# A change to a kernel

A Trainium2 kernel in raw Bass. Each change is traced through the code before it is run; then its result is given, and at the end why.

## The inputs

The reference program's inputs, by name, type and shape:

~~~text
x: float32 [128, 64, 128]
ctx_1024: float32 [128, 64, 128]
mask_BxS2_if0: int32 [128, 64]
mask_1x1xSxS2_if1: int32 [1, 1, 64, 64]
L0_attn_Wq: float32 [128, 128]
L0_attn_bq: float32 [128]
L0_attn_Wk: float32 [128, 128]
L0_attn_bk: float32 [128]
L0_attn_Wv: float32 [128, 128]
L0_attn_bv: float32 [128]
L0_attn_dist_emb: float32 [255, 8]
L0_attn_Wo: float32 [128, 128]
L0_attn_bo: float32 [128]
L0_attn_ln_gamma: float32 [128]
L0_attn_ln_beta: float32 [128]
L0_xattn_Wk: float32 [128, 128]
L0_xattn_bk: float32 [128]
L0_xattn_Wv: float32 [128, 128]
L0_xattn_bv: float32 [128]
L0_xattn_Wq: float32 [128, 128]
L0_xattn_bq: float32 [128]
L0_xattn_Woff: float32 [80, 128]
L0_xattn_boff: float32 [80]
L0_xattn_Wo: float32 [128, 128]
L0_xattn_bo: float32 [128]
L0_ffn_w1: float32 [8, 128, 64]
L0_ffn_b1: float32 [8, 64]
L0_ffn_w2: float32 [8, 64, 128]
L0_ffn_b2: float32 [8, 128]
L0_ffn_centroids: float32 [8, 128]
L0_ffn_w_route: float32 [8, 128]
L1_attn_Wq: float32 [256, 128]
L1_attn_Wkv_down: float32 [64, 128]
L1_attn_Wk_up: float32 [256, 64]
L1_attn_Wv_up: float32 [256, 64]
L1_attn_Wo: float32 [128, 256]
L1_xattn_Wq: float32 [128, 128]
L1_xattn_bq: float32 [128]
L1_xattn_Wk: float32 [128, 128]
L1_xattn_bk: float32 [128]
L1_xattn_Wv: float32 [128, 128]
L1_xattn_bv: float32 [128]
L1_xattn_Wo: float32 [128, 128]
L1_xattn_bo: float32 [128]
L1_ffn_gate_W: float32 [128, 8]
L1_ffn_gate_b: float32 [8]
L1_ffn_expert_W: float32 [8, 128, 128]
L1_ffn_expert_b: float32 [8, 128]
~~~

## The kernel

This version passes the check below. Parts that the changes do not touch are left out, as marked.

~~~python
from contextlib import ExitStack
import concourse.bass as bass
from concourse import mybir
F32 = mybir.dt.float32
F16 = mybir.dt.float16
BF16 = mybir.dt.bfloat16
I32 = mybir.dt.int32
ALU = mybir.AluOpType
ACT = mybir.ActivationFunctionType
AX = mybir.AxisListType.X
B, S, D = 128, 64, 128
P = 128
TILES = B * S // P
G = 2
PHASE = {"a0": 0, "g0": 1, "f0": 2, "a1": 2, "a2": 3, "f1": 3}
# ... lines 16 to 18 left out
H16, D8 = 16, 8
H8, D32 = 8, 32
NK = 5
HP = H16 // 2
NS = HP * NK * 2
# ... lines 24 to 26 left out
R8 = float(D8) ** -0.5
R32 = float(D32) ** -0.5
NEG = -1e9 * float(D8) ** 0.5
EPS_LN = 1e-5
QT = 4
M_SLOTS = 4
UNITS = 512
# ... lines 34 to 46 stand in the diff
    "f0_gates": 1, "f0_gatesT": 1, "f0_gated": 1,
    "f1_xT": 1, "f1_shifted": 1, "f1_exp": 1, "f1_p": 1, "f1_rank": 1,
})
for _n in ("a0i", "a0", "g0", "f0", "a1", "a2", "f1"):
    SIGNALS.update({f"{_n}_var": 1, f"{_n}_rstd": 1})
SIGNALS["out_x"] = 1
def psum_plan():
    plan = {"M": {}, "S": {}}
    for stage, g in ORDER:
        for kind, name in STAGE_USES.get(stage, ()):
            d = plan[kind]
            n = M_SLOTS if kind == "M" else 2
            before = list(d)[len(d) - n] if len(d) >= n else None
            d[(name, g)] = (len(d) % n, len(d) // n, before)
    return plan
def slots(stage):
    p = PHASE[stage[:2]]
    return range(p * G, (p + 1) * G)
# ... lines 65 to 71 stand in the diff
     ("f1_A", 2), ("f1_B", 4), ("f1_B2", 4), ("f1_C", 9), ("f1_D", 3), ("f1_E", 2)],
]
def interleave(chains):
    at = []
    for p, chain in enumerate(chains):
        total, done = sum(w for _, w in chain), 0
        for stage, w in chain:
            at.append((done / total, p, stage))
            done += w
    return [stage for _, _, stage in sorted(at)]
ORDER = [(stage, g) for stage in interleave(CHAINS) for g in slots(stage)]
STAGE_USES = {}
for _l in ("a0", "a1", "a2"):
# ... lines 85 to 94 left out
STAGE_USES["a1_L"] = [("M", "a1_lat")]
STAGE_USES.update({
    "g0_A": [("M", "g0_xT")],
    "g0_B": [("M", "g0_q"), ("M", "g0_kv")],
    "g0_C": [("M", "g0_off")],
    "g0_D": [("M", "g0_idxT")],
    "g0_E0": [("M", f"g0_eq{n}") for n in range(5)],
# ... lines 102 to 108 stand in the diff
    "f0_C": [("M", "f0_gT")],
    "f0_D": [("M", "f0_gb")],
    "f0_E": [("M", "f0_o")],
    "f1_A": [("M", "f1_xT")],
    "f1_B": [("M", "f1_gs")],
    "f1_C": [("S", "f1_y"), ("M", "f1_gT")],
    "f1_D": [("M", "f1_b")],
})
READ_BY = {"a0_scores": "a0_summed", "a1_scores": "a1_shifted", "a2_scores": "a2_shifted", "a1_lat": "a1_latent",
           "g0_xT": "g0_cT", "g0_q": "g0_qtok", "g0_kv": "g0_kv", "g0_off": "g0_pos", "g0_idxT": "g0_idxT",
           "f0_xT": "f0_xT", "f0_lg": "f0_logits", "f0_h": "f0_h", "f0_gT": "f0_gatesT", "f0_gb": "f0_gated",
           "f1_xT": "f1_xT", "f1_gs": "f1_scored", "f1_y": "f1_mixed", "f1_gT": "f1_gatesT", "f1_b": "f1_biased", "a0_xT": "a0_xT", "a1_xT": "a1_xT", "a2_xT": "a2_cT"}
for _l in ("a0", "a1", "a2"):
    READ_BY.update({f"{_l}_qk": f"{_l}_qk", f"{_l}_v": f"{_l}_v", f"{_l}_pT0": f"{_l}_probsT0", f"{_l}_pT1": f"{_l}_probsT1",
# ... lines 123 to 132 stand in the diff
    u = ap.unsqueeze(axis)
    shape = list(u.shape)
    shape[axis] = n
    return u.broadcast_to(shape)
def decoder_kernel(nc, A, out):
    tok = lambda a: a.rearrange("b s d -> (b s) d").rearrange("(t p) d -> t p d", p=P)
    x_t, ctx_t, out_t = tok(A["x"]), tok(A["ctx"]), tok(out)
    rel = nc.dram_tensor("rel_scores", [B, S, H16, S], F32, kind="Internal").ap()
    rel_t = rel.rearrange("b l h r -> (b l) (h r)").rearrange("(t p) n -> t p n", p=P)
    with ExitStack() as ctx:
        def sb(name, shape, dt=F32, c=ctx):
            return c.enter_context(nc.sbuf_tensor(name, shape, dt))
        def sem(name):
            return ctx.enter_context(nc.semaphore(name))
        psS = ctx.enter_context(nc.psum_tensor("psS", [P, 2, 2 * UNITS], F32))
        psM = ctx.enter_context(nc.psum_tensor("psM", [P, M_SLOTS, UNITS], F32))
        loaded_weights = sem("loaded_weights")
        prepared = sem("prepared")
        x4_loaded = sem("x4_loaded")
        rel_stored = sem("rel_stored")
        x_loaded = sem("x_loaded")
        c_loaded = {p: sem(f"c_loaded{p}") for p in (1, 3)}
        out_stored = sem("out_stored")
        sig = {n: sem(n) for n in SIGNALS}
        m_full = [sem(f"m_full{i}") for i in range(M_SLOTS)]
        s_full = [sem(f"s_full{i}") for i in range(2)]
        dve_step = sem("dve_step")
        rel_loaded = [sem(f"rel_loaded{g}") for g in range(G)]
        pool_step = sem("pool_step")
        turn_sems = range(sig[next(iter(SIGNALS))].num, pool_step.num + 1)
        W = {}
        for name, a in A.items():
            if name in ("x", "ctx") or name.startswith("rel_") or name.startswith("bc_"):
                continue
            W[name] = sb("w_" + name, list(a.shape), a.dtype)
        for name, a in A.items():
# ... lines 169 to 177 left out
        bqm = {l: sb(f"{l}_bqm", [P, 4]) for l in ("a0", "a2")}
# ... lines 179 to 181 left out
        with ExitStack() as c0:
# ... lines 183 to 189 left out
            with nc.Block() as block:
                @block.sync
                def _(sp):
                    sp.sem_inc(rel_stored, 1)
                    sp.sem_inc(out_stored, 1)
                    for name, w in W.items():
# ... lines 196 to 202 left out
                        else:
                            sp.dma_start(w[:], a).then_inc(loaded_weights, 16)
                    sp.dma_start(emb[:, 0, :], A["rel_fwd"]).then_inc(loaded_weights, 16)
                    sp.dma_start(emb[:, 1, :], A["rel_rev"]).then_inc(loaded_weights, 16)
                    sp.dma_start(m2[S:P, :], A["mask_ss"]).then_inc(loaded_weights, 16)
                @block.vector
                def _(dve):
                    steps = [0]
                    def link(ins):
                        steps[0] += 1
                        ins.then_inc(dve_step, 1)
                        dve.wait_ge(dve_step, steps[0])
# ... lines 215 to 225 left out
                    for p in range(2):
                        dve.tensor_scalar(lsel[:, p, :], W["seq_of_tile"][:, p * TILES:(p + 1) * TILES], lrow[:, 1:2],
                                          None, ALU.mult).then_inc(prepared, 1)
# ... lines 229 to 236 left out
                    dve.tensor_scalar(cn[:, :], W["centroids"][:, :], css[:, 2:3], None, ALU.mult).then_inc(prepared, 1)
# ... lines 238 to 256 left out
        with ExitStack() as c1:
            q_all = sb("q_all", [P, B * S], c=c1)
            k_all = sb("k_all", [P, B * S], c=c1)
            with ExitStack() as c2:
                x4 = sb("x_quad", [P, QT, D], c=c2)
                xT4 = sb("xT_quad", [P, QT * P], c=c2)
                with nc.Fori(0, TILES // QT) as it:
                    with nc.Block() as block:
                        @block.sync
                        def _(sp):
                            sp.dma_start(x4[:, :, :], x_t[bass.ds(it * QT, QT)].rearrange("g p d -> p g d")).then_inc(
                                x4_loaded, 16)
                        @block.tensor
                        def _(pe):
                            pe.wait_ge(x4_loaded, it * 16 + 16)
# ... lines 272 to 274 left out
                            pe.wait_ge(sig["a0_xT"], 1)
# ... lines 276 to 278 left out
                        def _(act):
                            act.wait_ge(m_full[0], 1)
                            act.copy(xT4[:, :], psM[:, 0, :]).then_inc(sig["a0_xT"], 1)
# ... lines 282 to 290 left out
            with ExitStack() as c2:
# ... lines 292 to 295 left out
                CH = 4
# ... lines 297 to 299 left out
                with nc.Fori(0, HP // 2) as it:
                    with nc.Block() as block:
# ... lines 302 to 324 left out
                        def _(act):
                            act.wait_ge(rel_stored, it * (16 * NCH) + 1)
                            for j in range(2):
                                for c in range(NCH):
                                    n = j * NCH + c
                                    act.wait_ge(k_full, n + 1)
                                    src = banks[n % 4].rearrange("p (r h l) -> p r h l", h=2, l=S)
# ... lines 332 to 335 left out
                        def _(dve):
                            for j in range(2):
                                for way in range(2):
                                    for h in range(2):
                                        dve.tensor_scalar(epair[:, j, way, h, :], emb[:, way, :],
                                                          W["head16"][:, bass.ds(it * 4 + (2 * j + h), 1)], None,
                                                          ALU.mult).then_inc(pair_ready, 1)
                            for j in range(2):
                                dve.wait_ge(k_free, (j + 1) * NCH)
                                for c in range(NCH):
                                    n = j * NCH + c
                                    dve.wait_ge(q_full, n + 1)
                                    part = rbuf[j][:, c * CH:(c + 1) * CH, :, :].rearrange("p l h r -> p (l h r)")
                                    dve.tensor_tensor(part, banks[4 + n % 4], part, ALU.add).then_inc(q_free, 1)
                        @block.sync
                        def _(sp):
                            for j in range(2):
                                for c in range(NCH // 2):
                                    sp.wait_ge(q_free, j * NCH + 2 * c + 2)
# ... lines 355 to 363 left out
        x_in = gs("x_in", [P, D], (0,))
        c_in = gs("c_in", [P, D], (1, 3))
# ... lines 366 to 379 left out
        small = gs("small", [P, 3, NS], (1, 2, 3))
# ... lines 381 to 390 left out
        kbd = [None if g // G == 1 else work[g][:, 0:1024].rearrange("p (t b h r) -> p t b h r", t=2, b=2, h=4) if g // G == 2
# ... lines 392 to 398 left out
        q_tok = hbuf
        dist = gs("dist", [P, 2, NS], (1,))
        hat = gs("hat", [P, HP * NK, 2, 2], (1,))
# ... lines 402 to 404 left out
        onehot = view(low, (1,), lambda w: w[:, :].bitcast(BF16).rearrange("p (n q) -> p n q", q=P))
        kv = view(low, (1,), lambda w: w[:, 0:UNITS])
        kvc = view(low, (1,), lambda w: w[:, UNITS:1280].bitcast(BF16).rearrange("p (c n) -> p c n", c=3))
        bigp = view(low, (1,), lambda w: w[:, :])
        table = gs("table", [P, 3, 2, UNITS], (1,), BF16)
        wts = view(mix, (1,), lambda w: w[:, 2 * P:2 * P + 2 * NS])
        lc = gs("lc", [P, 3], (1,))
        samp = gs("samp", [P, 2 * HP * NK, 32], (1,))
        def after(eng, name, g, k=None):
            per = SIGNALS[name]
            k = per if k is None else k
            g = g % G
            first = IN_FIRST_HALF.get(name, per)
            eng.wait_ge(sig[name], g * first + k if k <= first else G * first + g * (per - first) + k - first)
# ... lines 419 to 425 left out
        def fullM(eng, name, g):
            s, n, _ = plan["M"][(name, g)]
            eng.wait_ge(m_full[s], n + 1)
            return psM[:, s, :]
# ... lines 430 to 448 left out
        def tile(turn, g):
            return bass.ds(((turn + (PAIRS - g // G)) % PAIRS) * G + g % G, 1)
        all_rel = 16 * (S // 8) * HP + 1
        with nc.Block() as block:
# ... lines 453 to 470 left out
            def _(pool):
                pool.wait_ge(rel_stored, all_rel)
                for g in slots("g0"):
                    pool.memset(table[g][:], 0.0).then_inc(pool_step, 1)
            @block.sync
            def _(sp):
                sp.wait_ge(rel_stored, all_rel)
                for g in slots("a0"):
                    sp.dma_start(x_in[g][:, :], x_t[g]).then_inc(x_loaded, 16)
                for l in ("g0", "a2"):
                    p = PHASE[l]
                    for g in slots(l):
                        sp.dma_start(c_in[g][:, :], ctx_t[(PAIRS - p) * G + g % G]).then_inc(c_loaded[p], 16)
        nc.all_engine_barrier(sems_to_clear=turn_sems)
        with nc.Fori(0, TURNS) as it:
            with nc.Block() as block:
                @block.sync
# ... lines 488 to 505 stand in the diff
                        if l in x_ready:
                            after(pe, x_ready[l], g)
                        elif g % G == 0 and l == "a0":
                            pe.wait_ge(x_loaded, (it + 1) * (16 * G))
                        elif g % G == 0 and l in ("g0", "a2"):
                            pe.wait_ge(c_loaded[PHASE[l]], (it + 1) * (16 * G))
                        ps, full = takeM(pe, f"{l}_xT", g)
# ... lines 513 to 516 left out
                    def qk(l, g):
# ... lines 518 to 528 left out
                        else:
                            kin = xT[g][:, :] if l == "a0" else cT[g][:, 0:P]
                            pe.matmul(ps[:, 0:P], W[f"{l}_wq"][:, :], xT[g][:, :], start=True, stop=True)
                            mm = pe.matmul(ps[:, P:2 * P], W[f"{l}_wk"][:, :], kin, start=True, stop=True)
                        mm.then_inc(full, 1)
                    def values(l, g):
                        vin, vw, vk = {"a0": (xT, W["a0_wv"], S), "a1": (latT, W["a1_wv"], 2 * S), "a2": (cT, W["a2_wv"], S)}[l]
                        vin = vin[g]
                        ps, full = takeM(pe, f"{l}_v", g)
                        for b in range(2):
                            for p in range(2):
                                mm = pe.matmul(ps[S * p:S * p + S, b * vk:(b + 1) * vk], vin[:, b * S:(b + 1) * S],
                                               vw[:, p * vk:(p + 1) * vk], start=True, stop=True)
                        mm.then_inc(full, 1)
                    def scores(l, g):
                        after(pe, f"{l}_masked", g)
# ... lines 545 to 592 left out
                    def sample_inputs(g):
# ... lines 594 to 616 left out
                    def spread_idx(g, hf):
                        after(pe, "g0_idxT", g)
                        for u in range(5 * hf, 5 * hf + 5):
                            ps, full = takeM(pe, f"g0_eq{u}", g)
                            for i in range(4):
                                half, n = divmod(4 * u + i, 20)
                                mm = pe.matmul(ps[:, i * P:(i + 1) * P], W["spread"][:, n * P:(n + 1) * P],
                                               idxT[g][:, half, :], start=True, stop=True)
# ... lines 625 to 633 stand in the diff
                                for k in range(NK):
                                    for part in range(3):
                                        rhs = table[g][:, part, :, (b * HP + n) * 32:(b * HP + n + 1) * 32].rearrange(
                                            "p h (w d) -> p w h d", d=D8)
                                        mm = pe.matmul(ps[b * S:(b + 1) * S, k * 64:(k + 1) * 64],
                                                       onehot[g][:, (n - 4 * hf) * NK + k, b * S:(b + 1) * S], rhs,
                                                       start=(part == 0), stop=(part == 2))
# ... lines 641 to 650 left out
                    def transpose_gates(g):
                        after(pe, "f0_gates", g)
                        ps, full = takeM(pe, "f0_gT", g)
                        pe.transpose(ps[0:E, 0:P], small[g][:, 0, 0:E], ident[:, :]).then_inc(full, 1)
# ... lines 655 to 678 left out
                    def transpose_gates1(g):
                        after(pe, "f1_gates", g)
                        ps, full = takeM(pe, "f1_gT", g)
                        pe.transpose(ps[0:E, 0:P], small[g][:, 0, 0:E], ident[:, :]).then_inc(full, 1)
# ... lines 683 to 686 left out
                    run = {"g0_B": sample_inputs, "g0_C": offsets, "g0_D": transpose_idx,
                           "g0_E0": lambda g: spread_idx(g, 0), "g0_F0": lambda g: sample(g, 0),
                           "g0_E1": lambda g: spread_idx(g, 1), "g0_F1": lambda g: sample(g, 1),
                           "f0_B": router, "f0_C": transpose_gates, "f0_D": spread_gates, "f0_E": experts_out,
                           "a1_L": latent, "f1_B": scores1,
                           "f1_C": lambda g: (expert_outputs(g), transpose_gates1(g)), "f1_D": expert_bias}
                    for stage, g in ORDER:
                        l, s = stage.split("_")
                        if stage in run:
# ... lines 696 to 702 stand in the diff
                        elif stage in STAGE_USES:
                            {"B": qk, "V": values, "C": scores, "D": transpose_probs, "E": probs_values, "F": transpose_ctx,
                             "G": project}[s](l, g)
                @block.scalar
                def _(act):
                    def copy_xT(l, g):
                        ps = fullM(act, f"{l}_xT", g)
                        ins = act.copy(xT[g][:, :], ps[:, 0:P])
                        ins.then_inc(sig[f"{l}_xT"], 1)
                        if l in ("g0", "a2"):
                            act.copy(cT[g][:, 0:P], ps[:, P:2 * P]).then_inc(sig[f"{l}_cT"], 1)
                    def copy_qk(l, g):
# ... lines 715 to 718 left out
                        else:
                            for c in range(4):
                                act.activation(qm[g][:, c, :], ps[:, 0:P], ACT.Identity, bias=bqm[l][:, c:c + 1],
                                               scale=W["group4"][:, c:c + 1]).then_inc(sig[f"{l}_qk"], 1)
                            act.activation(qk_sb[g][:, 1, :], ps[:, P:2 * P], ACT.Identity,
                                           bias=W[f"{l}_bk"][:, 0:1]).then_inc(sig[f"{l}_qk"], 1)
                    def exponential(l, g):
                        n = heads_of[l][0] * S
                        after(act, f"{l}_shifted", g)
                        act.activation(probs[g][:, 0:n], probs[g][:, 0:n], ACT.Exp,
                                       scale=R32 if l == "a1" else R8).then_inc(sig[f"{l}_probs"], 1)
# ... lines 730 to 735 left out
                    def copy_ctxT(l, g):
                        ps = fullM(act, f"{l}_cT", g)
                        n = 2 if l == "a1" else 1
                        act.copy(attT[g][:, 0:n, :].rearrange("p c q -> p (c q)"), ps[:, 0:n * P]).then_inc(sig[f"{l}_ctxT"], 1)
                    def latent(g):
                        ps = fullM(act, "a1_lat", g)
                        act.copy(latT[g][:, :], ps[0:LAT, 0:P]).then_inc(sig["a1_latent"], 1)
                    def high_parts(g):
                        after(act, "g0_kv", g)
                        act.copy(kvc[g][:, 0, :], kv[g][:, :]).then_inc(sig["g0_hi"], 1)
                    def middle_parts(g):
                        after(act, "g0_rest", g)
                        act.copy(kvc[g][:, 1, :], kv[g][:, :]).then_inc(sig["g0_mid"], 1)
                    def hats(g):
                        after(act, "g0_dist", g)
                        act.activation(dist[g][:, :, :], dist[g][:, :, :], ACT.Abs).then_inc(sig["g0_hat"], 1)
                    def idxT_copy(g):
                        ps = fullM(act, "g0_idxT", g)
                        act.copy(idxT[g][:, :, :].rearrange("p c q -> p (c q)"), ps[0:81, 0:2 * P]).then_inc(sig["g0_idxT"], 1)
# ... lines 755 to 764 stand in the diff
                            act.copy(samp[g][:, n * 10:(n + 1) * 10, :].rearrange("p n w -> p (n w)"), ps[:, 0:NK * 64]).then_inc(
                                sig["g0_sampled"], 1)
                    def sample_exp(g):
                        after(act, "g0_shifted", g)
                        act.activation(small[g][:, 1, :], small[g][:, 1, :], ACT.Exp, scale=0.5 * R8).then_inc(sig["g0_probs"], 1)
                    def logits(g):
                        ps = fullM(act, "f0_lg", g)
                        act.copy(small[g][:, 2, 0:2 * E], ps[:, 0:2 * E]).then_inc(sig["f0_logits"], 1)
# ... lines 773 to 776 left out
                    def gate_exp(g):
                        after(act, "f0_shifted", g)
                        act.activation(small[g][:, 1, 0:E], small[g][:, 1, 0:E], ACT.Exp).then_inc(sig["f0_exp"], 1)
# ... lines 780 to 782 left out
                    def gatesT1(g):
                        ps = fullM(act, "f1_gT", g)
                        act.copy(latT[g][0:E, :], ps[0:E, 0:P]).then_inc(sig["f1_gatesT"], 1)
                    def gate1_exp(g):
                        after(act, "f1_shifted", g)
                        act.activation(small[g][:, 1, 0:E], small[g][:, 1, 0:E], ACT.Exp).then_inc(sig["f1_exp"], 1)
# ... lines 789 to 795 stand in the diff
                        run[f"{l}_A"] = [lambda g, l=l: copy_xT(l, g)]
                    for l in ("a0", "a1", "a2"):
                        for s, f in (("B", copy_qk), ("C", exponential), ("D", copy_probsT), ("F", copy_ctxT)):
                            run[f"{l}_{s}"] = [lambda g, l=l, f=f: f(l, g)]
                    for stage, g in ORDER:
                        for f in run.get(stage, ()):
                            f(g)
                @block.vector
                def _(dve):
                    steps = [0]
                    def link(ins):
                        steps[0] += 1
                        ins.then_inc(dve_step, 1)
                        dve.wait_ge(dve_step, steps[0])
                    def bc(name, n=D):
                        return W["bc_" + name][:, 0:n]
                    def values(l, g):
# ... lines 813 to 816 left out
                        for p in range(2):
                            r = slice(S * p, S * p + S)
                            src = ps[r, 0:2 * n * d].rearrange("p (b n d) -> p b n d", b=2, n=n)
# ... lines 820 to 824 left out
                            ins.then_inc(sig[f"{l}_v"], 1)
                    def shift(l, g):
# ... lines 827 to 831 left out
                        src = ps[:, 0:n]
                        if l == "a0":
                            dve.wait_ge(rel_loaded[g], 16)
                            dve.tensor_tensor(pr, src, pr, ALU.add).then_inc(sig["a0_summed"], 1)
                            after(dve, "a0_summed", g)
                            src = pr
                        if l == "a2":
                            dve.copy_predicated(src.rearrange("p (h r) -> p h r", r=S), spread(masked[:, :], 1, heads),
                                                spread(negs[:, 0:1].broadcast_to([P, heads]), 2, S)).then_inc(sig["a2_where"], 1)
                            after(dve, "a2_where", g)
                        link(dve.tensor_reduce(rmax[g][:, 0:heads], src.rearrange("p (h r) -> p h r", r=S), AX, ALU.max))
                        dve.tensor_tensor(pr3, src.rearrange("p (h r) -> p h r", r=S),
                                          spread(rmax[g][:, 0:heads], 2, S),
                                          ALU.subtract).then_inc(sig[f"{l}_shifted"], 1)
                    def masks(l, g):
                        after(dve, f"{l}_qk", g)
# ... lines 848 to 856 stand in the diff
                        o = ps[:, 0:heads * (d + 1)].rearrange("p (h d) -> p h d", h=heads)
                        link(dve.reciprocal(rmax[g][:, 0:heads].unsqueeze(2), o[:, :, d:d + 1]))
                        dve.tensor_tensor(att[g][:, 0:heads * d].rearrange("p (h d) -> p h d", h=heads), o[:, :, 0:d],
                                          spread(rmax[g][:, 0:heads], 2, d), ALU.mult).then_inc(sig[f"{l}_ctx"], 1)
# ... lines 861 to 866 left out
                    def residual(l, g):
                        ps = fullM(dve, f"{l}_o", g)
                        add = x_of[l][g][:, :] if l in ("a1", "f0") else xb[g][:, :]
                        if l in ("a0", "g0", "a2"):
                            after(dve, f"{l}_xb", g)
                        dve.tensor_tensor(hbuf[g][:, :], ps[:, 0:D], add, ALU.add).then_inc(sig[f"{l}_added"], 1)
                        after(dve, f"{l}_added", g)
                        moments("a0i" if l == "a0" else l, g)
# ... lines 875 to 887 left out
                    def sample_inputs(g):
                        ps = fullM(dve, "g0_q", g)
                        dve.tensor_scalar(qk_sb[g][:, 0, :], ps[:, 0:P], W["g0_bq"][:, 0:1], None, ALU.add).then_inc(sig["g0_qT"], 1)
                        dve.tensor_tensor(q_tok[g][:, :], ps[:, P:2 * P], bc("g0_bq"), ALU.add).then_inc(sig["g0_qtok"], 1)
                        ps = fullM(dve, "g0_kv", g)
                        dve.tensor_tensor(kv[g][:, :].rearrange("p (n w) -> p n w", n=2 * HP), ps.rearrange("p (n w) -> p n w", n=2 * HP),
                                          bc("g0_bkv", UNITS).rearrange("p (n w) -> p n w", n=2 * HP), ALU.add).then_inc(sig["g0_kv"], 1)
# ... lines 895 to 919 stand in the diff
                            link(dve.tensor_scalar(hat[g][:, :, e, :], dist[g][:, e, :].rearrange("p (n h) -> p n h", h=2),
                                                   -1.0, 1.0, ALU.mult, ALU.add))
                        hh = hat[g][:, :, :, :].rearrange("p n e h -> p (n e h)")
# ... lines 923 to 935 stand in the diff
                        link(dve.tensor_tensor(sc[:, :], sc[:, :], hh, ALU.mult))
                        sv = sc[:, :].rearrange("p (n e h) -> p n e h", e=2, h=2)
                        s1 = small[g][:, 1, :]
                        s1n = s1.rearrange("p (n h) -> p n h", h=2)
                        link(dve.tensor_tensor(s1n, sv[:, :, 0, :], sv[:, :, 1, :], ALU.add))
                        by_head = s1.rearrange("p (n k h) -> p n h k", n=HP, h=2)
                        mx = rmax[g][:, :].rearrange("p (n h) -> p n h", h=2)
                        link(dve.tensor_reduce(mx, by_head, AX, ALU.max))
                        k3 = s1.rearrange("p (n k h) -> p n k h", n=HP, h=2)
# ... lines 945 to 951 stand in the diff
                        k3 = s1.rearrange("p (n k h) -> p n k h", n=HP, h=2)
                        mx = rmax[g][:, :].rearrange("p (n h) -> p n h", h=2)
                        mxb = spread(mx, 2, NK)
                        after(dve, "g0_probs", g)
                        link(dve.tensor_reduce(mx, by_head, AX, ALU.add))
# ... lines 957 to 967 stand in the diff
                        link(dve.tensor_tensor(hbuf[g][:, :], x_f[g][:, :], x_f[g][:, :], ALU.mult))
                        dve.tensor_reduce(rstd[g][:, 0:1], hbuf[g][:, :], AX, ALU.add).then_inc(sig["f0_sq"], 1)
                    def route(g):
                        lg = small[g][:, 2, :]
# ... lines 972 to 978 left out
                        dve.tensor_scalar(small[g][:, 1, 0:E], lg[:, 16:24], lg[:, 24:25], None, ALU.subtract).then_inc(sig["f0_shifted"], 1)
                    def route_gates(g):
# ... lines 981 to 985 left out
                        dve.tensor_scalar(small[g][:, 0, 0:E], lg[:, 40:48], lg[:, 49:50], None, ALU.mult).then_inc(sig["f0_gates"], 1)
                    def gate_hidden(g):
                        ps = fullM(dve, "f0_gb", g)
                        after(dve, "f0_h", g)
                        dve.tensor_tensor(hT[g][:, :], hT[g][:, :], ps, ALU.mult).then_inc(sig["f0_gated"], 1)
                    def mixture(g):
                        ps = fullM(dve, "f1_gs", g)
                        lg = small[g][:, 2, :]
                        dve.tensor_tensor(lg[:, 0:E], ps[:, 0:E], bc("f1_gb", E), ALU.add).then_inc(sig["f1_scored"], 1)
# ... lines 995 to 997 left out
                        dve.tensor_scalar(small[g][:, 1, 0:E], lg[:, 0:E], lg[:, 8:9], None, ALU.subtract).then_inc(sig["f1_shifted"], 1)
                    def mixture_gates(g):
# ... lines 1000 to 1003 left out
                        dve.tensor_scalar(lg[:, 16:24], small[g][:, 1, 0:E], lg[:, 10:11], None, ALU.mult).then_inc(sig["f1_p"], 1)
                    def mixture_weights(g):
# ... lines 1006 to 1013 left out
                        dve.tensor_scalar(small[g][:, 0, 0:E], lg[:, 32:40], lg[:, 12:13], 0.5, ALU.mult,
                                          ALU.mult).then_inc(sig["f1_gates"], 1)
                    def mixture_out(g):
                        after(dve, "f1_gates", g)
                        ps = fullS(dve, "f1_y", g)
                        dve.tensor_tensor(probs[g][:, :].rearrange("p (e f) -> p e f", e=E), ps.rearrange("p (e f) -> p e f", e=E),
                                          spread(small[g][:, 0, 0:E], 2, D), ALU.mult).then_inc(sig["f1_mixed"], 1)
# ... lines 1021 to 1023 left out
                    def finish(g):
                        ps = fullM(dve, "f1_b", g)
                        dve.tensor_tensor(hbuf[g][:, :], ps[:, 0:D], hbuf[g][:, :], ALU.add).then_inc(sig["f1_biased"], 1)
                        after(dve, "f1_biased", g)
                        moments("f1", g)
                    def output(g):
# ... lines 1030 to 1038 stand in the diff
                           "a0_H": [inner_norm], "a0_I": [lambda g: hand_over("a0", g)],
                           "a1_H": [lambda g: hand_over("a1", g)], "a2_H": [lambda g: hand_over("a2", g)],
                           "f1_B": [mixture], "f1_B2": [mixture_gates], "f1_C": [mixture_weights, mixture_out],
                           "f1_D": [finish], "f1_E": [output]}
                    for l in ("a0", "a1", "a2"):
                        for s, f in (("C", shift), ("E", normalise), ("G", residual)):
                            run[f"{l}_{s}"] = [lambda g, l=l, f=f: f(l, g)]
# ... lines 1046 to 1051 left out
                def _(pool):
                    steps = [0]
                    def link(ins):
                        steps[0] += 1
                        ins.then_inc(pool_step, 1)
                        pool.wait_ge(pool_step, steps[0])
                    def bias_residual(l, g):
                        after(pool, f"{l}_xT", g)
                        pool.tensor_tensor(xb[g][:, :], x_of[l][g][:, :], W[f"bc_{l}_bo"][:, :], ALU.add).then_inc(sig[f"{l}_xb"], 1)
# ... lines 1061 to 1064 left out
                    def sampling_index(g):
# ... lines 1066 to 1084 left out
                        link(pool.tensor_tensor(w[1], w[1], w[0], ALU.subtract))
                        link(pool.tensor_scalar(w[1], w[1], 0.0, float(S - 2), ALU.max, ALU.min))
                        i0 = idx[g][:, :, 0:40]
                        pool.tensor_scalar(i0, w[1].rearrange("p (a n) -> p a n", a=2), -32.0, None,
                                           ALU.add).then_inc(sig["g0_idx"], 1)
                        after(pool, "g0_idx", g, 1)
# ... lines 1091 to 1096 stand in the diff
                        other = spread(p, 1, E)
                        own = spread(p, 2, E)
                        r3 = ranks[g][:, :].rearrange("p (a b) -> p a b", a=E)
                        d3 = pw[g][:, 1, 0:64].rearrange("p (a b) -> p a b", a=E)
                        e3 = pw[g][:, 0, 0:64].rearrange("p (a b) -> p a b", a=E)
                        link(pool.tensor_tensor(d3, other, own, ALU.subtract))
                        link(pool.tensor_scalar(r3, d3, 0.0, None, ALU.is_gt))
                        link(pool.tensor_scalar(e3, d3, 0.0, None, ALU.is_equal))
                        link(pool.tensor_tensor(e3, e3, W["bc_lower"][:, :].rearrange("p (a b) -> p a b", a=E), ALU.mult))
                        pool.tensor_tensor(r3, r3, e3, ALU.add).then_inc(sig["f1_rank"], 1)
                    def norm_of_x(g):
# ... lines 1108 to 1114 stand in the diff
                           "f1_D": lambda g: rsqrt("f1", g, EPS_LN)}
                    for stage, g in ORDER:
                        if stage in run:
                            run[stage](g)
            nc.all_engine_barrier(sems_to_clear=turn_sems)
        nc.sync.wait_ge(out_stored, 16 * G * TURNS + 1)
        for loaded in (x_loaded, c_loaded[1], c_loaded[3]):
            nc.sync.wait_ge(loaded, 16 * G * (TURNS + 1))
def _layout(i):
# ... lines 1124 to 1145 left out
    wv = split_heads(i["L0_xattn_Wv"].T, H16, D8).reshape(D, 2, HP, 1, D8)
# ... lines 1147 to 1218 left out
~~~

## The check

Each version is built for the chip and then run in the instruction-level simulator with its race detector on. The run must end, and the outputs must be finite and agree with the reference within bounds. A version can fail by a data race, a semaphore race, a deadlock, NaN or inf, wrong values, a read of memory that it has not written, or a refusal by the build. The simulator fills memory that was never written with NaN and refuses most reads of bytes that still belong to an earlier tile.

## Change 1, to the kernel above

~~~diff
--- before.py
+++ after.py
@@ -34,13 +34,13 @@
 SIGNALS = {}
 for _l in ("a0", "a1", "a2"):
     SIGNALS.update({
-        f"{_l}_xT": 1, f"{_l}_qk": 2 if _l == "a1" else 5, f"{_l}_masked": 8 if _l == "a1" else 4, f"{_l}_v": 2, f"{_l}_shifted": 1, f"{_l}_probs": 1,
+        f"{_l}_xT": 1, f"{_l}_qk": 2 if _l == "a1" else 5, f"{_l}_masked": 2 if _l == "a1" else 1, f"{_l}_v": 2, f"{_l}_shifted": 1, f"{_l}_probs": 1,
         f"{_l}_probsT0": 1, f"{_l}_probsT1": 1, f"{_l}_ctx": 1, f"{_l}_ctxT": 1, f"{_l}_xb": 1, f"{_l}_added": 1,
     })
 SIGNALS.update({
     "g0_cT": 1, "a2_cT": 1, "a1_latent": 1, "a0_x": 1, "a1_x": 1, "a2_x": 1, "g0_x": 1, "f0_x": 1, "f1_x": 1,
     "g0_xT": 1, "g0_qT": 1, "g0_qtok": 1, "g0_pos": 1, "g0_kv": 1, "g0_hi": 1, "g0_rest": 1, "g0_mid": 1,
-    "g0_table": 6, "g0_dist": 1, "g0_idx": 2, "g0_idxT": 1, "g0_hat": 1, "g0_onehotA": 7, "g0_onehotV": 3, "g0_added": 1, "f0_added": 1, "a0_summed": 1, "a2_where": 1, "f1_scored": 1, "f1_mixed": 1,
+    "g0_lo": 1, "g0_table": 32, "g0_products": 1, "g0_weights": 1, "g0_weighted": 1, "g0_dist": 1, "g0_idx": 2, "g0_idxT": 1, "g0_hat": 1, "g0_onehot": 10, "g0_added": 1, "f0_added": 1, "a0_summed": 1, "a2_where": 1, "f1_scored": 1, "f1_mixed": 1,
     "f1_gates": 1, "f1_gatesT": 1, "f1_biased": 1, "g0_sampled": 8,
     "g0_shifted": 1, "g0_probs": 1, "g0_ctx": 1, "g0_ctxT": 1, "g0_xb": 1,
     "f0_xT": 1, "f0_sq": 1, "f0_rnorm": 1, "f0_logits": 1, "f0_h": 4, "f0_shifted": 1, "f0_exp": 1,
@@ -65,7 +65,7 @@
 CHAINS = [
     [("a0_A", 2), ("a0_B", 3), ("a0_V", 2), ("a0_C", 9), ("a0_D", 6), ("a0_E", 4), ("a0_F", 2), ("a0_G", 3), ("a0_H", 3), ("a0_I", 3)],
     [("g0_A", 2), ("g0_B", 5), ("g0_C", 2), ("g0_B2", 3), ("g0_B3", 7), ("g0_D", 3), ("g0_E0", 5), ("g0_F0", 6), ("g0_E1", 5),
-     ("g0_F1", 6), ("g0_G", 10), ("g0_G2", 10), ("g0_H", 3), ("g0_I", 2)],
+     ("g0_F1", 6), ("g0_G", 10), ("g0_G2", 6), ("g0_G3", 4), ("g0_H", 3), ("g0_I", 2)],
     [("f0_A", 3), ("f0_B", 7), ("f0_C", 4), ("f0_D", 3), ("f0_E", 4), ("f0_F", 2),
      ("a1_A", 2), ("a1_L", 2), ("a1_B", 3), ("a1_V", 2), ("a1_C", 6), ("a1_D", 4), ("a1_E", 4), ("a1_F", 2), ("a1_G", 3), ("a1_H", 2)],
     [("a2_A", 2), ("a2_B", 3), ("a2_V", 2), ("a2_C", 9), ("a2_D", 6), ("a2_E", 4), ("a2_F", 2), ("a2_G", 3), ("a2_H", 2),
@@ -102,7 +102,7 @@
     "g0_F0": [("M", f"g0_s{n}") for n in range(HP // 2)],
     "g0_E1": [("M", f"g0_eq{n}") for n in range(5, 10)],
     "g0_F1": [("M", f"g0_s{n}") for n in range(HP // 2, HP)],
-    "g0_G2": [("M", "g0_cT")],
+    "g0_G3": [("M", "g0_cT")],
     "g0_H": [("M", "g0_o")],
     "f0_A": [("M", "f0_xT")],
     "f0_B": [("M", "f0_lg"), ("M", "f0_h")],
@@ -123,10 +123,9 @@
                     f"{_l}_pv": f"{_l}_ctx"})
 for _l in ("a0", "g0", "f0", "a1", "a2"):
     READ_BY.update({f"{_l}_cT": f"{_l}_ctxT", f"{_l}_o": f"{_l}_added"})
-ONEHOT_BY = "AVAVAAVAAA"
-IN_FIRST_HALF = {"g0_sampled": 4, "g0_onehotA": ONEHOT_BY[:5].count("A"), "g0_onehotV": ONEHOT_BY[:5].count("V")}
+IN_FIRST_HALF = {"g0_sampled": 4, "g0_onehot": 5}
 for _n in range(10):
-    READ_BY[f"g0_eq{_n}"] = (f"g0_onehot{ONEHOT_BY[_n]}", ONEHOT_BY[:_n + 1].count(ONEHOT_BY[_n]))
+    READ_BY[f"g0_eq{_n}"] = ("g0_onehot", _n + 1)
 for _n in range(HP):
     READ_BY[f"g0_s{_n}"] = ("g0_sampled", _n + 1)
 def spread(ap, axis, n):
@@ -488,18 +487,29 @@
                 def _(sp):
                     for g in slots("a0"):
                         sp.dma_start(probs[g][:, :], rel_t[tile(it, g)].rearrange("o p d -> (o p) d")).then_inc(rel_loaded[g], 16)
-                    for l in ("g0", "a2"):
-                        for g in slots(l):
-                            after(sp, f"{l}_cT", g)
-                            sp.dma_start(c_in[g][:, :], ctx_t[tile(it + 1, g)].rearrange("o p d -> (o p) d")).then_inc(
-                                c_loaded[PHASE[l]], 16)
-                    for g in slots("f1"):
+                    def next_context(l, g):
+                        after(sp, f"{l}_cT", g)
+                        sp.dma_start(c_in[g][:, :], ctx_t[tile(it + 1, g)].rearrange("o p d -> (o p) d")).then_inc(
+                            c_loaded[PHASE[l]], 16)
+                    def next_input(g):
+                        after(sp, "a0_x", g)
+                        sp.dma_start(x_in[g][:, :], x_t[tile(it + 1, g)].rearrange("o p d -> (o p) d")).then_inc(x_loaded, 16)
+                    def fill_table(g):
+                        after(sp, "g0_hi", g)
+                        after(sp, "g0_mid", g)
+                        after(sp, "g0_lo", g)
+                        for p in range(2):
+                            r = slice(S * p, S * p + S)
+                            sp.dma_start(table[g][r, :, p, :], kvc[g][r, :, :]).then_inc(sig["g0_table"], 16)
+                    def store(g):
                         after(sp, "out_x", g)
                         sp.dma_start(out_t[tile(it, g)].rearrange("o p d -> (o p) d"), x_out[g][:, :]).then_inc(
                             out_stored, 16)
-                    for g in slots("a0"):
-                        after(sp, "a0_x", g)
-                        sp.dma_start(x_in[g][:, :], x_t[tile(it + 1, g)].rearrange("o p d -> (o p) d")).then_inc(x_loaded, 16)
+                    run = {"g0_C": lambda g: next_context("g0", g), "a2_C": lambda g: next_context("a2", g),
+                           "g0_B3": fill_table, "f1_E": store, "a0_I": next_input}
+                    for stage, g in ORDER:
+                        if stage in run:
+                            run[stage](g)
                 @block.tensor
                 def _(pe):
                     def transpose_x(l, g):
@@ -625,9 +635,7 @@
                             mm.then_inc(full, 1)
                     def sample(g, hf):
                         after(pe, "g0_table", g)
-                        upto = 5 * hf + 5
-                        after(pe, "g0_onehotA", g, ONEHOT_BY[:upto].count("A"))
-                        after(pe, "g0_onehotV", g, ONEHOT_BY[:upto].count("V"))
+                        after(pe, "g0_onehot", g, 5 * hf + 5)
                         for n in range(4 * hf, 4 * hf + 4):
                             ps, full = takeM(pe, f"g0_s{n}", g)
                             for b in range(2):
@@ -696,7 +704,7 @@
                             run[stage](g)
                         elif s == "A":
                             transpose_x(l, g)
-                        elif stage == "g0_G2":
+                        elif stage == "g0_G3":
                             transpose_ctx(l, g)
                         elif stage == "g0_H":
                             project(l, g)
@@ -755,10 +763,9 @@
                     def onehots(g, hf):
                         after(act, "g0_table", g)
                         for u in range(5 * hf, 5 * hf + 5):
-                            if ONEHOT_BY[u] == "A":
-                                ps = fullM(act, f"g0_eq{u}", g)
-                                act.activation(onehot[g][:, 4 * u - 20 * hf:4 * u - 20 * hf + 4, :].rearrange("p n q -> p (n q)"), ps,
-                                               ACT.Relu).then_inc(sig["g0_onehotA"], 1)
+                            ps = fullM(act, f"g0_eq{u}", g)
+                            act.activation(onehot[g][:, 4 * u - 20 * hf:4 * u - 20 * hf + 4, :].rearrange("p n q -> p (n q)"), ps,
+                                           ACT.Relu).then_inc(sig["g0_onehot"], 1)
                     def copy_samples(g, hf):
                         for n in range(4 * hf, 4 * hf + 4):
                             ps = fullM(act, f"g0_s{n}", g)
@@ -789,7 +796,7 @@
                     run = {"g0_B": [high_parts], "g0_B2": [middle_parts], "g0_D": [idxT_copy, hats],
                            "g0_E0": [lambda g: onehots(g, 0)], "g0_F0": [lambda g: copy_samples(g, 0)],
                            "g0_E1": [lambda g: onehots(g, 1)], "g0_F1": [lambda g: copy_samples(g, 1)],
-                           "g0_G": [sample_exp], "g0_G2": [lambda g: copy_ctxT("g0", g)],
+                           "g0_G": [sample_exp], "g0_G3": [lambda g: copy_ctxT("g0", g)],
                            "f0_B": [logits, gate_exp], "f0_C": [gatesT], "a1_L": [latent],
                            "f1_B": [gate1_exp], "f1_C": [gatesT1]}
                     for l in ("a0", "g0", "f0", "a1", "a2", "f1"):
@@ -848,9 +855,8 @@
                         for t in range(2 if l == "a1" else 1):
                             src = qk_sb[g][:, 2 + t if l == "a1" else 1, :].rearrange("p (b r) -> p b r", b=2)
                             m = W["group4"] if l == "a1" else W["within4"]
-                            for c in range(4):
-                                dve.tensor_scalar(kbd[g][:, t, :, c, :], src, m[:, c:c + 1], None,
-                                                  ALU.mult).then_inc(sig[f"{l}_masked"], 1)
+                            dve.tensor_tensor(kbd[g][:, t, :, :, :], spread(src, 2, 4),
+                                              spread(spread(m[:, :], 1, 2), 3, S), ALU.mult).then_inc(sig[f"{l}_masked"], 1)
                     def normalise(l, g):
                         heads, d = heads_of[l]
                         ps = fullM(dve, f"{l}_pv", g)
@@ -895,25 +901,13 @@
                     def subtract_high(g):
                         after(dve, "g0_hi", g)
                         dve.tensor_tensor(kv[g][:, :], kv[g][:, :], kvc[g][:, 0, :], ALU.subtract).then_inc(sig["g0_rest"], 1)
-                    def fill_table(g):
+                    def low_parts(g):
                         after(dve, "g0_mid", g)
-                        link(dve.tensor_tensor(kvc[g][:, 2, :], kv[g][:, :], kvc[g][:, 1, :], ALU.subtract))
-                        for p in range(2):
-                            r = slice(S * p, S * p + S)
-                            for part in range(3):
-                                dve.tensor_copy(table[g][r, part, p, :], kvc[g][r, part, :]).then_inc(sig["g0_table"], 1)
+                        dve.tensor_tensor(kvc[g][:, 2, :], kv[g][:, :], kvc[g][:, 1, :], ALU.subtract).then_inc(sig["g0_lo"], 1)
                     def positions(g):
                         ps = fullM(dve, "g0_off", g)
                         dve.scalar_tensor_tensor(out=pos[g][:, :], in0=ps[:, 0:NS], scalar=W["query_pos"][:, 0:1],
                                                  in1=bc("off", NS), op0=ALU.add, op1=ALU.add).then_inc(sig["g0_pos"], 1)
-                    def onehots(g, hf):
-                        if hf:
-                            after(dve, "g0_sampled", g, 4)
-                        for u in range(5 * hf, 5 * hf + 5):
-                            if ONEHOT_BY[u] == "V":
-                                ps = fullM(dve, f"g0_eq{u}", g)
-                                dve.tensor_scalar(onehot[g][:, 4 * u - 20 * hf:4 * u - 20 * hf + 4, :].rearrange("p n q -> p (n q)"), ps, 0.0,
-                                                  None, ALU.max).then_inc(sig["g0_onehotV"], 1)
                     def hat_weights(g):
                         after(dve, "g0_hat", g)
                         for e in range(2):
@@ -923,13 +917,7 @@
                         link(dve.tensor_scalar(hh, hh, 0.0, None, ALU.max))
                     def sampled_attention(g):
                         n40 = HP * NK
-                        after(dve, "g0_sampled", g)
-                        after(dve, "g0_qtok", g)
-                        sm = samp[g]
-                        kp = bigp[g][:, :].rearrange("p (n k w) -> p n k w", n=HP, k=2 * NK)
-                        kin = sm[:, :, 0:16].rearrange("p (n k) w -> p n k w", n=HP)
-                        q4 = spread(q_tok[g][:, :].rearrange("p (n w) -> p n w", n=HP), 2, 2 * NK)
-                        link(dve.tensor_tensor(kp, kin, q4, ALU.mult))
+                        after(dve, "g0_products", g)
                         sc = wts[g]
                         link(dve.tensor_reduce(sc[:, :], bigp[g][:, :].rearrange("p (n d) -> p n d", d=D8), AX, ALU.add))
                         hh = hat[g][:, :, :, :].rearrange("p n e h -> p (n e h)")
@@ -945,7 +933,7 @@
                         mxb = spread(mx, 2, NK)
                         dve.tensor_tensor(k3, k3, mxb, ALU.subtract).then_inc(sig["g0_shifted"], 1)
                     def sampled_values(g):
-                        sm, sc, s1 = samp[g], wts[g], small[g][:, 1, :]
+                        sc, s1 = wts[g], small[g][:, 1, :]
                         s1n = s1.rearrange("p (n h) -> p n h", h=2)
                         sv = sc[:, :].rearrange("p (n e h) -> p n e h", e=2, h=2)
                         by_head = s1.rearrange("p (n k h) -> p n h k", n=HP, h=2)
@@ -957,11 +945,9 @@
                         link(dve.tensor_scalar(rmax[g][:, :], rmax[g][:, :], 2.0, None, ALU.mult))
                         link(dve.reciprocal(rmax[g][:, :], rmax[g][:, :]))
                         link(dve.tensor_tensor(k3, k3, mxb, ALU.mult))
-                        link(dve.tensor_tensor(sv, hat[g][:, :, :, :],
-                                               spread(s1n, 2, 2), ALU.mult))
-                        vin = sm[:, :, 16:32].rearrange("p n (h d) -> p n h d", h=2)
-                        wv = spread(sc[:, :].rearrange("p (n h) -> p n h", h=2), 3, D8)
-                        link(dve.tensor_tensor(bigp[g][:, :].rearrange("p (n h d) -> p n h d", h=2, d=D8), vin, wv, ALU.mult))
+                        dve.tensor_tensor(sv, hat[g][:, :, :, :], spread(s1n, 2, 2), ALU.mult).then_inc(sig["g0_weights"], 1)
+                    def sum_samples(g):
+                        after(dve, "g0_weighted", g)
                         dve.tensor_reduce(att[g][:, 0:P].rearrange("p (n w) -> p n w", n=HP),
                                           bigp[g][:, :].rearrange("p (n k w) -> p n w k", n=HP, k=2 * NK), AX, ALU.add).then_inc(sig["g0_ctx"], 1)
                     def squares(g):
@@ -1030,9 +1016,9 @@
                         if g % G == 0:
                             dve.wait_ge(out_stored, it * (16 * G) + 1)
                         norm("f1", g, x_out[g][:, :]).then_inc(sig["out_x"], 1)
-                    run = {"g0_B": [sample_inputs], "g0_C": [positions], "g0_B2": [subtract_high], "g0_B3": [fill_table],
-                           "g0_D": [hat_weights], "g0_E0": [lambda g: onehots(g, 0)], "g0_E1": [lambda g: onehots(g, 1)],
-                           "g0_G": [sampled_attention], "g0_G2": [sampled_values], "g0_H": [lambda g: residual("g0", g)],
+                    run = {"g0_B": [sample_inputs], "g0_C": [positions], "g0_B2": [subtract_high], "g0_B3": [low_parts],
+                           "g0_D": [hat_weights],
+                           "g0_G": [sampled_attention], "g0_G2": [sampled_values], "g0_G3": [sum_samples], "g0_H": [lambda g: residual("g0", g)],
                            "g0_I": [lambda g: hand_over("g0", g)],
                            "f0_A": [squares], "f0_B": [route], "f0_C": [route_gates], "f0_D": [gate_hidden],
                            "f0_E": [lambda g: residual("f0", g)], "f0_F": [lambda g: hand_over("f0", g)],
@@ -1091,6 +1077,19 @@
                         pool.tensor_tensor(idx[g][:, :, 40:80], i0, i0, ALU.mult).then_inc(sig["g0_idx"], 1)
                         link(pool.tensor_tensor(dist[g][:, 0, :], w[2], w[1], ALU.subtract))
                         pool.tensor_scalar(dist[g][:, 1, :], dist[g][:, 0, :], -1.0, None, ALU.add).then_inc(sig["g0_dist"], 1)
+                    def key_products(g):
+                        after(pool, "g0_sampled", g)
+                        after(pool, "g0_qtok", g)
+                        kin = samp[g][:, :, 0:16].rearrange("p (n k) w -> p n k w", n=HP)
+                        q4 = spread(q_tok[g][:, :].rearrange("p (n w) -> p n w", n=HP), 2, 2 * NK)
+                        pool.tensor_tensor(bigp[g][:, :].rearrange("p (n k w) -> p n k w", n=HP, k=2 * NK), kin, q4,
+                                           ALU.mult).then_inc(sig["g0_products"], 1)
+                    def weigh_values(g):
+                        after(pool, "g0_weights", g)
+                        vin = samp[g][:, :, 16:32].rearrange("p n (h d) -> p n h d", h=2)
+                        wv = spread(wts[g][:, :].rearrange("p (n h) -> p n h", h=2), 3, D8)
+                        pool.tensor_tensor(bigp[g][:, :].rearrange("p (n h d) -> p n h d", h=2, d=D8), vin, wv,
+                                           ALU.mult).then_inc(sig["g0_weighted"], 1)
                     def ranks_of(g):
                         after(pool, "f1_p", g)
                         p = small[g][:, 2, 16:24]
@@ -1108,7 +1107,7 @@
                         after(pool, "f0_sq", g)
                         pool.tensor_tensor(rstd[g][:, 1:2], rstd[g][:, 0:1], mhalf[:, :], ALU.pow).then_inc(sig["f0_rnorm"], 1)
                     run = {"a0_B": lambda g: bias_residual("a0", g), "g0_B": lambda g: bias_residual("g0", g),
-                           "a2_B": lambda g: bias_residual("a2", g), "g0_C": sampling_index, "f0_A": norm_of_x, "f1_B2": ranks_of,
+                           "a2_B": lambda g: bias_residual("a2", g), "g0_C": sampling_index, "g0_G": key_products, "g0_G2": weigh_values, "f0_A": norm_of_x, "f1_B2": ranks_of,
                            "a0_G": lambda g: rsqrt("a0i", g, 1e-12), "a0_H": lambda g: rsqrt("a0", g, EPS_LN),
                            "g0_H": lambda g: rsqrt("g0", g, EPS_LN), "f0_E": lambda g: rsqrt("f0", g, EPS_LN),
                            "a1_G": lambda g: rsqrt("a1", g, EPS_LN), "a2_G": lambda g: rsqrt("a2", g, EPS_LN),
~~~

### Trace

1. The diff, hunk by hunk.
- SIGNALS: `masked` becomes 1 (2 for a1). `g0_table` goes 6 to 32. New names are `g0_lo`, `g0_products`, `g0_weights`, `g0_weighted`. `g0_onehot` is 10 and replaces the A/V pair.
- CHAINS and STAGE_USES: `g0_G2` is split into `g0_G2` and `g0_G3`, and the PSUM use `g0_cT` moves to `g0_G3`.
- READ_BY and IN_FIRST_HALF: `g0_eq{n}` is released by `("g0_onehot", n + 1)`, with 5 in the first half.
- sync: its context, store and input loops become functions run in ORDER, and it gains `fill_table`, two DMAs per g from `kvc[g]` to `table[g]`.
- tensor: one onehot wait in `sample`, and `transpose_ctx` at `g0_G3`.
- scalar: all ten onehot copies, and `copy_ctxT` at `g0_G3`.
- vector: one 4-D masked multiply. `low_parts` replaces the table copies, and `onehots` and both big products are removed.
- gpsimd: `key_products` and `weigh_values` write `bigp[g]`.

2. Masked multiply. Is the shape right? The output `kbd[g][:, t, :, :, :]` is [128, 2, 4, 64]. `src` is [128, 2, 64], and `spread(src, 2, 4)` gives [128, 2, 4, 64]. `m` is indexed by columns 0..3; `spread(m, 1, 2)` gives [128, 2, 4], and a spread at axis 3 by 64 gives the same 4-D shape. Each element is still src times the mask column of its head. There is one increment per t: 1 for a0 and a2, 2 for a1, matching SIGNALS. `after(pe, f"{l}_masked", g)` uses the full count. This closes.

3. Onehot counts. ACT increments run E0 g=0 (1..5), E0 g=1 (6..10), E1 g=0 (11..15), E1 g=1 (16..20). In local terms `after` with first=5, k=5 waits for 5 and 10. With k=10 it waits for 2*5 + g*5 + 5, which is 15 and 20. For READ_BY at n=6, g=0, k=7 gives 10+0+2 = 12, the second E1 copy. All agree.
The removed Vector block took `after(dve, "g0_sampled", g, 4)` with it. Does ACT overwrite the first-half onehots while PE reads them? In ACT's order F0 comes before E1, and `copy_samples(g, 0)` waits on the full semaphores of samples 0..3, whose matmuls read those slots. MATMULs complete in program order per the Trainium skill's TensorE page. Closed by `ps = fullM(act, f"g0_s{n}", g)`.

4. Pool products. `key_products` waits for all 8 `g0_sampled` and for `g0_qtok`. The last sample copy follows the last onehot matmul, so `bigp`, which shares `low` with `onehot`, is free. Vector then waits for `g0_products` before its reduce. That reduce is linked before the chain reaches `g0_weights`, so `weigh_values` may overwrite `bigp`. `sum_samples` waits for `g0_weighted`.
`wts` is complete at `g0_weights`. `q_tok` is `hbuf`; the g0 residual that rewrites it comes after Vector's wait on `g0_products`. All operands are SBUF, so Pool's lack of PSUM access does not matter. The [128, 80, 2, 8] and [128, 8, 10, 16] shapes are the ones Vector used. Does Pool read what another Q7 core wrote? No: producers are ACT or Vector, with semaphores. Closed.

5. Stage order. `g0_ctx` is now signalled at `g0_G3`, the same stage in which PE transposes and ACT copies `g0_cT`. All engines walk one ORDER and `psum_plan` follows it. SP waits for `g0_hi`, `g0_mid` and `g0_lo` at `g0_B3`; these are made at B, B2 and B3. The table is first needed at `g0_E0`. `next_context` waits for a `cT` made at stage A, and `store` waits for `out_x` made at f1_E. The handler of `a0_x` is in an omitted body, but its `hand_over` is registered at `a0_I`, the stage where SP waits. No cycle appears.

6. Table DMA contents. `table[g][r, :, p, :]` is [64, 3, 512] bf16 and `kvc[g][r, :, :]` is [64, 3, 512] bf16. Dim 0 carries the partitions and there is no cast, so HWDGE is allowed. The other p blocks keep the zero memset made before the loop. `kvc` part 2 is complete at `g0_lo`, parts 0 and 1 at `g0_hi` and `g0_mid`. Contents close.

7. Table DMA counts. Each g issues two DMAs with `.then_inc(sig["g0_table"], 16)`, so 32 per g. `after` gives ACT and PE `wait_ge(32)` for g=0 and `wait_ge(64)` for g=1. Totals match, so there is no hang. But can increments other than g=0's meet the wait for 32?
Label the DMAs a0, a1 (g=0) and b0, b1 (g=1). SP issues a0 and a1, then continues through ORDER; `g0_B3` for g=1 is next for this stage. Its waits are `g0_hi`, `g0_mid` and `g0_lo` of g=1 only. They come from ACT and Vector casting work that does not depend on a0 or a1. No SP wait on `g0_table` stands between them, and ACT's wait for 32 sits at `g0_E0`, after both B3 entries. So all four DMAs can be in flight on one semaphore.

8. Is there an order on the queue that saves it? The Trainium skill's DMA page says completion is not FIFO per issuing engine. It also says a wait for a multiple of 16 can be met by a later DMA's engine increments when two in-flight DMAs share a semaphore. Here 16 + 8 + 8 from a0, a1 and b0 reaches 32 with a1 unfinished. Nothing closes the question.

9. Consequence. After 32, ACT writes `onehot[0]`: 20*128 bf16 = 5120 bytes, which covers fp32 words 0..1279 of `low[0]`. `kvc[0]` is words 512..1279 and may still be read by a1. PE may also read `table[0]` before a1 lands. The wait for 64 at g=1 is a complete total and is safe.

10. The other DMA semaphores, as a contrast. `x_loaded` is waited for at `(it + 1) * (16 * G)`, the total over both tiles. `c_loaded` is split by phase and waited for in full. `rel_loaded[g]` is one semaphore per g. `out_stored` is waited for at whole-turn totals. Only `g0_table` is waited for at an intermediate total.

11. Weighing. Masks, onehot counts, Pool products and stage order close. The fault is g=0's wait for 32 on `g0_table`, which g=1's DMAs can help meet. It follows from the program's order, and turn 0 already contains it. A data race on `kvc[0]` or `table[0]` is its downstream effect; the ambiguous wait comes first. The forecast is a semaphore race reported on `g0_table`.

Verdict before the run: it fails with a semaphore race (chance of passing: 9 in 100).

### Result

The version failed with a semaphore race.

~~~text
SemaphoreRace: Activation (I-2365) waits for semaphore $162 g0_table >= 32, which can be met by SP (I-1130) (incremented it to 16), SP (I-1131) (incremented it to 32) and also by SP (I-1135) (incremented it to 48), SP (I-1136) (incremented it to 64): on hardware the wait may pass after either.
~~~

## Trying a fix

Steps 7 and 8 found this fault. Activation's wait for `g0_table >= 32` counts the first tile's DMAs I-1130 and I-1131, while the second tile's I-1135 and I-1136 (48, 64) are already in flight on the same semaphore. Each tile needs its own semaphore, cleared every turn; the other printed DMA waits need no change.

~~~diff
--- before.py
+++ after.py
@@ -41,5 +41,5 @@
     "g0_cT": 1, "a2_cT": 1, "a1_latent": 1, "a0_x": 1, "a1_x": 1, "a2_x": 1, "g0_x": 1, "f0_x": 1, "f1_x": 1,
     "g0_xT": 1, "g0_qT": 1, "g0_qtok": 1, "g0_pos": 1, "g0_kv": 1, "g0_hi": 1, "g0_rest": 1, "g0_mid": 1,
-    "g0_lo": 1, "g0_table": 32, "g0_products": 1, "g0_weights": 1, "g0_weighted": 1, "g0_dist": 1, "g0_idx": 2, "g0_idxT": 1, "g0_hat": 1, "g0_onehot": 10, "g0_added": 1, "f0_added": 1, "a0_summed": 1, "a2_where": 1, "f1_scored": 1, "f1_mixed": 1,
+    "g0_lo": 1, "g0_products": 1, "g0_weights": 1, "g0_weighted": 1, "g0_dist": 1, "g0_idx": 2, "g0_idxT": 1, "g0_hat": 1, "g0_onehot": 10, "g0_added": 1, "f0_added": 1, "a0_summed": 1, "a2_where": 1, "f1_scored": 1, "f1_mixed": 1,
     "f1_gates": 1, "f1_gatesT": 1, "f1_biased": 1, "g0_sampled": 8,
     "g0_shifted": 1, "g0_probs": 1, "g0_ctx": 1, "g0_ctxT": 1, "g0_xb": 1,
@@ -158,4 +158,5 @@
         dve_step = sem("dve_step")
         rel_loaded = [sem(f"rel_loaded{g}") for g in range(G)]
+        table_filled = [sem(f"table_filled{g}") for g in range(G)]
         pool_step = sem("pool_step")
         turn_sems = range(sig[next(iter(SIGNALS))].num, pool_step.num + 1)
@@ -501,5 +502,5 @@
                         for p in range(2):
                             r = slice(S * p, S * p + S)
-                            sp.dma_start(table[g][r, :, p, :], kvc[g][r, :, :]).then_inc(sig["g0_table"], 16)
+                            sp.dma_start(table[g][r, :, p, :], kvc[g][r, :, :]).then_inc(table_filled[g % G], 16)
                     def store(g):
                         after(sp, "out_x", g)
@@ -635,5 +636,5 @@
                             mm.then_inc(full, 1)
                     def sample(g, hf):
-                        after(pe, "g0_table", g)
+                        pe.wait_ge(table_filled[g % G], 32)
                         after(pe, "g0_onehot", g, 5 * hf + 5)
                         for n in range(4 * hf, 4 * hf + 4):
@@ -762,5 +763,5 @@
                         act.copy(idxT[g][:, :, :].rearrange("p c q -> p (c q)"), ps[0:81, 0:2 * P]).then_inc(sig["g0_idxT"], 1)
                     def onehots(g, hf):
-                        after(act, "g0_table", g)
+                        act.wait_ge(table_filled[g % G], 32)
                         for u in range(5 * hf, 5 * hf + 5):
                             ps = fullM(act, f"g0_eq{u}", g)
~~~

Each `table_filled` semaphore receives exactly two increments of 16 per turn, and both readers wait for 32, its whole total, so no other tile's DMA can help. Both semaphores are made before `pool_step`, inside `turn_sems`, and are cleared at the barrier after both waits. One semaphore more in total is needed; $162 for `g0_table` suggests that 256 is not reached. A use of `g0_table` in a left-out line, or a second hidden race, remains the main risk. Chance of passing: 86 in 100.

The patched version passed the check.

The pass confirms that one semaphore per g0 tile removes the report, and the check found no second fault behind it; the patched version was not run on a chip. This cures the fault: each wait for 32 is the full total of one tile's two DMAs, and no order between tiles is added. The overlap of the tiles' DMAs and the whole change stay, for one semaphore more. No other printed wait shows the slip.

## Why change 1 failed

The deciding rule is on the Trainium skill's DMA page: each SDMA engine that a DMA uses counts by itself, and completion is not FIFO per issuing engine, so a wait below the full total of the DMAs in flight on a semaphore does not show that the DMAs it counts have landed, unless each DMA that it does not count is ordered after that wait or after the DMAs that it counts. Before the change, six Vector `tensor_copy` instructions per tile, on one in-order engine, made the count.

On a chip the result could be wrong (not run): ACT may overwrite `kvc` through `onehot` while a DMA reads it, or PE may read an unfilled `table`.

The trace in hindsight. The verdict and its forecast were right; steps 7 and 8 decided the case and hold. Step 9 is false in its indices, and "`kvc[0]` or `table[0]`" in step 11 repeats them: `slots("g0")` is `range(2, 4)`, so the first tile's buffers are `kvc[2]`, `table[2]` and `low[2]`; 0 is only `g % G`. Its sizes hold: 20 * 128 * 2 = 5120 bytes, words 0 to 1279, which overlap `kvc` at 512 to 1279. The data race of step 9 was never reported; in the patched version both readers wait for both DMAs of their tile, so that race is closed. Step 5 rests partly on the omitted `hand_over` body.

To carry over. When engine copies that fill a buffer become DMAs, check whether a DMA that a wait does not count can raise the same semaphore while being ordered neither after that wait nor after the DMAs that the wait counts. One semaphore per tile, waited for at that tile's full count, removes the ambiguity; a wait for the joint total would do so too, but it would make the first tile wait for the second.
